# A change to a kernel

A Trainium2 kernel in raw Bass. Each change is traced through the code before it is run; then its result is given, and at the end why.

## The inputs

From the reference program:

~~~python
kernel_name = 'mk_vit_tower_cls_d1_tok_img256_r4_8f4661'
~~~

The reference program's inputs, by name, type and shape:

~~~text
x: float32 [2, 64, 64, 64]
cls_tok: float32 [1, 1, 64]
L0_tok_bases: float32 [64, 3]
L0_tok_W_spline: float32 [64, 192]
L0_tok_b_spline: float32 [64]
L0_tok_W_base: float32 [64, 64]
L0_tok_b_base: float32 [64]
L0_attn_w_qkv: float32 [192, 64]
L0_attn_w_proj: float32 [64, 64]
L0_attn_b_proj: float32 [64]
L0_attn_rel_table: float32 [169, 8]
L0_attn_rel_index: int32 [2401]
L0_ffn_Wr: float32 [64, 64]
L0_ffn_br: float32 [64]
L0_ffn_W1: float32 [64, 64, 128]
L0_ffn_b1: float32 [64, 128]
L0_ffn_W2: float32 [64, 128, 64]
L0_ffn_b2: float32 [64, 64]
~~~

## The kernel

This version passes the check below. Parts that the changes do not touch are left out, as marked.

~~~python
import struct
from contextlib import ExitStack
import concourse.bass as bass
from concourse import mybir
ALU = mybir.AluOpType
ACT = mybir.ActivationFunctionType
AX = mybir.AxisListType
F32 = mybir.dt.float32
BF16 = mybir.dt.bfloat16
I32 = mybir.dt.int32
U32 = mybir.dt.uint32
RMAX = bass.bass_isa.ReduceOp.max
P = 128
C = 64
H = 8
HD = C // H
NB = 3
B = 2
PATCHES = 64 * 64
N = PATCHES + 1
TQ = 114
CT = 4
CH = TQ * CT
NCH = 9
NT = NCH * CT
NP = NCH * CH
LASTX = PATCHES - (NCH - 1) * CH
KB = 33
KP = KB * P
KG = 3
NG = KB // KG
WS2 = 49
WIN0 = PATCHES - WS2
TABLE = 169
WIN_COLS = -(-WS2 * WS2 // P)
PARTS = 3
SROWS = PARTS * PARTS * HD
# ... lines 38 to 43 stand in the diff
B1_ROW = C
B2_ROW = 96
PACK = HID + C
BLOCKS = (B * NT * TQ * TOP + EXPERTS * (P - 1)) // P + 1
BLOCKS += -BLOCKS % 8
CAP_BLOCKS = -(-(B * NT * TQ + P) // P)
VOID = EXPERTS * CAP_BLOCKS
# ... lines 51 to 56 left out
def vit_layer(nc, ins, out):
    ctx = ExitStack()
    with ctx:
        def keep(name, shape, dt=F32):
            return ctx.enter_context(nc.sbuf_tensor(name, shape, dt))
        def dram(name, shape, dt=F32):
# ... lines 63 to 68 left out
        t["qk_parts"] = dram("qk_parts", (B, PARTS, P, NP), BF16)
        t["v_rows"] = dram("v_rows", (B, KP, C))
        t["q_squares"] = dram("q_squares", (B * H, NP))
        t["head_tops"] = dram("head_tops", (2, B * H))
        t["window_rows"] = dram("window_rows", (P * WIN_COLS, H))
        t["shift_parts"] = dram("shift_parts", (B * H, PARTS, NP), BF16)
        t["row_max"] = dram("row_max", (B * H, KP))
# ... lines 76 to 85 stand in the diff
        t["gates"] = keep("gates", [P, B * NT, TOP])
        t["ids"] = keep("ids", [P, EXPERTS])
        t["moved"] = keep("moved", [P, EXPERTS])
        t["blocks"] = dram("blocks", (2, BLOCKS), I32)
        route(nc, ins, t)
        run_experts(nc, ins, t)
        combine(nc, t, out)
def embed_and_project(nc, ins, t):
    ctx = ExitStack()
    with ctx:
        ctx.enter_context(nc.cleanup_on_exit())
        def sb(name, shape, dt=F32):
            return ctx.enter_context(nc.sbuf_tensor(name, shape, dt))
        def ps(name, shape, dt=F32):
            return ctx.enter_context(nc.psum_tensor(name, shape, dt))
        def sem(name):
            return nc.alloc_semaphore(name)
# ... lines 103 to 108 stand in the diff
        qkv_raw = sb("qkv_raw", [C, 3, C])
# ... lines 110 to 132 left out
        xn = sb("xn", [P, B, CT, C])
# ... lines 134 to 140 stand in the diff
        zeros = sb("zeros", [P, C])
        kn = sb("kn", [H, B, NCH])
        kmax = sb("kmax", [H, B])
        qn = sb("qn", [H, B, CH])
# ... lines 145 to 150 stand in the diff
        ps_t = ps("ps_t", [P, 512])
        ps_v = ps("ps_v", [P, 512])
        w_in, ident, turned, turned_out, consts = (sem(n) for n in ("w_in", "ident", "turned", "turned_out", "consts"))
        packed = sem("packed")
# ... lines 155 to 162 left out
        padded, cls_in, zeroed, v_pad, held, packed_raw = (
# ... lines 164 to 169 stand in the diff
        cls_row = ins["cls_tok"].rearrange("a b c -> (a b) c")
# ... lines 171 to 173 left out
        block = ctx.enter_context(nc.Block())
        def chunks(eng, body):
# ... lines 176 to 181 stand in the diff
                sp.dma_start(dst, src).then_inc(w_in, 16)
# ... lines 183 to 185 left out
            load(spl_raw[:], ins["L0_tok_W_spline"].rearrange("e (c k) -> e c k", k=NB))
            load(base_raw[:], ins["L0_tok_W_base"])
# ... lines 188 to 191 left out
            load(qkv_raw[:], ins["L0_attn_w_qkv"].rearrange("(s e) c -> e s c", s=3))
            load(proj_raw[:], ins["L0_attn_w_proj"])
            load(bias_spline[:], ins["L0_tok_b_spline"].partition_broadcast(P))
            load(bias_base[:], ins["L0_tok_b_base"].partition_broadcast(P))
            for half in range(2):
# ... lines 197 to 202 stand in the diff
            sp.wait_ge(zeroed, 1)
            for b in range(B):
                sp.dma_start(t["v_rows"][b, NP:KP, :], zeros[0:KP - NP, :]).then_inc(v_pad, 16)
            def store(c, n):
                for b in range(B):
                    sp.wait_ge(parts_done[b], after(c))
                    sp.sem_inc(held, 1)
                    sp.dma_start(t["qk_parts"][b][:, :, bass.ds(c * CH, CH)].rearrange("s p n -> p s n"),
# ... lines 211 to 213 left out
                    sp.dma_start(t["v_rows"][b][bass.ds(c * CH, CH), :].rearrange("(i p) e -> p i e", p=TQ),
                                 vout[0:TQ, b]).then_inc(v_out[b], 16)
# ... lines 216 to 221 stand in the diff
                sp.dma_start(t["head_tops"][0:1, b * H:b * H + H].rearrange("a h -> h a"), kmax[:, b:b + 1]).then_inc(tops_out, 16)
# ... lines 223 to 240 stand in the diff
                for s in (eps_done, rstd_done):
# ... lines 242 to 251 left out
            pool.dma_start(win_index[0:whole, :], index[0:whole * WIN_COLS].rearrange("(p r) -> p r", r=WIN_COLS)).then_inc(index_in, 16)
            pool.dma_start(win_index[whole:whole + 1, 0:WS2 * WS2 - whole * WIN_COLS],
                           index[whole * WIN_COLS:WS2 * WS2].rearrange("(p r) -> p r", p=1)).then_inc(index_in, 16)
            pool.wait_ge(index_in, 32)
            for r in range(WIN_COLS):
                nc.gpsimd.indirect_dma_start(out=win_bias[:, r, :], out_offset=None, in_=ins["L0_attn_rel_table"],
                                             in_offset=bass.IndirectOffsetOnAxis(ap=win_index[:, r:r + 1], axis=0)).then_inc(gathered, 16)
            nc.gpsimd.memset(heads_f[:], 1.0).then_inc(consts, 1)
            pool.wait_ge(consts, 2)
            nc.gpsimd.affine_select(out=heads_f[:], in_=heads_f[:], compare_op=ALU.is_ge, fill=0.0, base=0,
                                    pattern=[[-C, 2], [-HD, H]], channel_multiplier=1).then_inc(consts, 1)
            pool.wait_ge(consts, 3)
            nc.gpsimd.affine_select(out=heads_f[:], in_=heads_f[:], compare_op=ALU.is_ge, fill=0.0, base=HD - 1,
                                    pattern=[[C, 2], [HD, H]], channel_multiplier=-1).then_inc(consts, 1)
            def step(c, n):
                for b in range(B):
                    pool.wait_ge(var_done[b], after(c))
                    pool.sem_inc(held, 1)
                    nc.gpsimd.tensor_scalar(var_eps[0:TQ, b], variance[0:TQ, b], 1.0 / C, EPS, ALU.mult,
                                            ALU.add).then_inc(eps_done[b], 1)
# ... lines 272 to 278 stand in the diff
                for s in (feat_done, xnT_done, qk_done, qksq_done, v_done, qn_done):
                    act.sem_inc(s[b], 1)
# ... lines 281 to 287 stand in the diff
                    for f in range(2):
# ... lines 289 to 294 stand in the diff
                    nc.scalar.copy(xnT[:, b], ps_t[0:C, 0:CH]).then_inc(xnT_done[b], 1)
                    act.wait_ge(qk_ps[b], after(c))
                    act.wait_ge(parts_done[b], before(c))
                    act.wait_ge(qksq_done[b], before(c))
                    nc.scalar.activation(qk[:, b], ps_qk[:, b, 0:CH], ACT.Copy, scale=qscale[:]).then_inc(qk_done[b], 1)
                    act.wait_ge(qk_done[b], after(c))
                    act.wait_ge(n_ps[b], before(c))
                    nc.scalar.activation(qksq[:, b], qk[:, b], ACT.Square).then_inc(qksq_done[b], 1)
                    act.wait_ge(v_ps[b], after(c))
                    act.wait_ge(v_out[b], 16 * before(c))
                    nc.scalar.copy(vout[0:TQ, b].rearrange("p i e -> p (i e)"), ps_v[0:TQ, 0:CT * C]).then_inc(v_done[b], 1)
# ... lines 306 to 312 stand in the diff
                for s in (silu_done, h_done, sum_done, mean_done, centre_done, square_done, var_done, norm_done, hi_done,
                          rest1_done, mid_done, rest2_done, parts_done, kn_done):
                    dve.sem_inc(s[b], 1)
            nc.vector.memset(zeros[:], 0.0).then_inc(zeroed, 1)
# ... lines 317 to 322 stand in the diff
                nc.vector.tensor_copy(mix_raw[:, f, half, :], src).then_inc(packed_raw, 1)
# ... lines 324 to 326 left out
            nc.vector.memset(slope[C:P, 1:2], 1.0).then_inc(packed, 1)
            nc.vector.memset(qscale[C:P, :], 1.0)
            nc.vector.memset(qscale[0:C, :], float(HD) ** -0.5).then_inc(packed, 1)
            nc.vector.tensor_tensor(bias_e[:], bias_spline[:], bias_base[:], ALU.add).then_inc(packed, 1)
            nc.vector.tensor_reduce(table_max[:], table[:], AX.X, ALU.max).then_inc(packed, 1)
            dve.wait_ge(consts, 4)
            nc.vector.tensor_copy(heads_of[:], heads_f[:]).then_inc(packed, 1)
            for n, (dst, src) in enumerate(((mixT[:, 0, :], ps_t[:, 0:C]), (mixT[:, 1, :], ps_t[:, C:2 * C]),
                                            (qkvT[:, 0:C], ps_t[0:C, 2 * C:3 * C]), (qkvT[:, C:2 * C], ps_t[0:C, 3 * C:4 * C]),
                                            (qkvT[:, 2 * C:], ps_t[0:C, 4 * C:5 * C]), (wprojT[0:C], ps_t[0:C, 5 * C:6 * C]))):
                dve.wait_ge(turned, 1)
# ... lines 338 to 348 stand in the diff
                    dve.wait_ge(mixed[b], after(c))
                    dst = h[0:TQ, bass.ds(tile, full), :]
                    psv = ps_h[:, b, 0:CT * C].rearrange("p (i e) -> p i e", e=C)
                    over = bias_e[0:TQ].unsqueeze(1).to_broadcast([TQ, full, C])
                    last = nc.vector.tensor_tensor(dst, psv[0:TQ, 0:full], over, ALU.add)
                    if full < CT:
                        rows = n - full * TQ
# ... lines 356 to 365 left out
                    nc.vector.tensor_tensor(centred[0:TQ, b], tok, neg_mean[0:TQ, b].unsqueeze(2).to_broadcast([TQ, CT, C]),
                                            ALU.add).then_inc(centre_done[b], 1)
                    dve.wait_ge(centre_done[b], after(c))
# ... lines 369 to 379 stand in the diff
                    nc.vector.tensor_copy(qkp[:, b, 0], qk[:, b]).then_inc(hi_done[b], 1)
                    dve.wait_ge(hi_done[b], after(c))
                    nc.vector.tensor_tensor(rest1[:, b], qk[:, b], qkp[:, b, 0], ALU.subtract).then_inc(rest1_done[b], 1)
                    dve.wait_ge(rest1_done[b], after(c))
# ... lines 384 to 393 stand in the diff
            nc.vector.tensor_scalar(table_max[:], table_max[:], 0.0, None, ALU.max).then_inc(table_done, 1)
            dve.wait_ge(window_in, 16)
            nc.vector.tensor_copy(window[:], win_raw[:].rearrange("n m h -> n h m")).then_inc(table_done, 1)
        @block.tensor
        def _(pe):
# ... lines 399 to 408 left out
                nc.tensor.transpose(ps_t[0:C, C * (2 + s):C * (3 + s)], qkv_raw[:, s, :], eye)
# ... lines 410 to 416 stand in the diff
                    for i in range(CT):
                        rows = min(TQ, n - i * TQ)
                        for f in range(2):
# ... lines 420 to 425 stand in the diff
                    pe.sem_inc(held, 1)
                    for i in range(CT):
                        last = nc.tensor.transpose(ps_t[0:C, TQ * i:TQ * i + TQ], xn[0:TQ, b, i, :], identity[0:TQ, 0:TQ])
                    last.then_inc(xnT_ps[b], 1)
                    pe.wait_ge(xnT_done[b], after(c))
                    pe.wait_ge(qk_done[b], before(c))
                    nc.tensor.matmul(ps_qk[:, b, 0:CH], qkvT[:, 0:2 * C], xnT[:, b], start=True, stop=True).then_inc(qk_ps[b], 1)
                    pe.wait_ge(v_done[1 - b], after(c) if b else before(c))
                    for i in range(CT):
# ... lines 435 to 447 stand in the diff
        rows = slice(j * PARTS * HD, (j + 1) * PARTS * HD)
        of_q = parts[j:j + 1, bass.ds(head * HD, HD), :].to_broadcast([PARTS, HD, NP])
        sp.dma_start(q_stack[rows, 0:NP], of_q).then_inc(done, 16)
        of_k = parts[:, bass.ds(head * HD + C, HD), :]
        sp.dma_start(k_stack[rows, 0:NP], of_k).then_inc(done, 16)
    if with_shift:
        of_shift = t["shift_parts"][bass.ds(b * H + head, 1)].rearrange("a s n -> (a s) n")
        sp.dma_start(q_stack[SROWS:STACK, 0:NP], of_shift).then_inc(done, 16)
def settle_shifts(nc, ins, t):
    ctx = ExitStack()
    with ctx:
        ctx.enter_context(nc.cleanup_on_exit())
        def sb(name, shape, dt=F32):
            return ctx.enter_context(nc.sbuf_tensor(name, shape, dt))
        def sem(name):
            return nc.alloc_semaphore(name)
# ... lines 464 to 474 left out
        q_stack = sb("m_q_stack", [SROWS, KP], BF16)
        k_stack = sb("m_k_stack", [SROWS, NP], BF16)
# ... lines 477 to 480 left out
        loaded, scaled, rooted, raised, top_done, top_shared, wide_done, flagged = (sem(n) for n in (
            "loaded", "scaled", "rooted", "raised", "top_done", "top_shared", "wide_done", "flagged"))
        split, parts_out = sem("split"), sem("s_parts_out")
        prepared, placed, stack_in, piece_done, piece_read, tile_done, head_out, max_in = (sem(n) for n in (
            "prepared", "placed", "m_stack_in", "piece_done", "piece_read", "tile_done", "head_out", "max_in"))
        held = sem("s_held")
# ... lines 487 to 492 left out
        def _(sp):
            sp.dma_start(shift[:], t["q_squares"].rearrange("g (s n) -> (g s) n", n=COLS)).then_inc(loaded, 16)
            per = P // (B * H)
            for n, dst in enumerate((k_top, bias_top)):
                sp.dma_start(dst[:], t["head_tops"][n].unsqueeze(1).unsqueeze(2).to_broadcast([B * H, per, 1])).then_inc(loaded, 16)
            sp.wait_ge(flagged, 1)
            wide_bound = sp.value_load(general[0:1, 0:1], min_val=0, max_val=1)
            with sp.If(wide_bound > 0):
                sp.sem_inc(head_out, 16)
                sp.wait_ge(prepared, 1)
                with sp.Fori(0, B) as b:
                    with sp.Fori(0, H) as n:
                        sp.wait_ge(tile_done, (b * H + n) * KB + 1)
# ... lines 506 to 534 left out
        def _(dve):
# ... lines 536 to 547 left out
            with dve.If(wide_bound > 0):
# ... lines 549 to 551 left out
                with dve.Fori(0, B * H) as n:
                    with dve.Fori(0, KB) as i:
# ... lines 554 to 558 left out
                        dve.wait_ge(piece_read, (n * KB + i) * PIECES + PIECES + BANKS)
                        dve.wait_ge(head_out, 16 * n + 16)
                        dve.sem_inc(held, 1)
                        nc.vector.tensor_reduce(row_tops[:, bass.ds(i, 1)], row_top[:], AX.X, ALU.max).then_inc(tile_done, 1)
# ... lines 563 to 566 left out
            nc.vector.tensor_scalar(parts[:, 0, :], shift[:], -1.0, None, ALU.mult).then_inc(split, 1)
            dve.wait_ge(split, 1)
            nc.vector.scalar_tensor_tensor(out=rest1[:], in0=shift[:], scalar=-1.0, in1=parts[:, 0, :], op0=ALU.mult,
                                           op1=ALU.subtract).then_inc(split, 1)
            dve.wait_ge(split, 2)
            nc.vector.tensor_copy(parts[:, 1, :], rest1[:]).then_inc(split, 1)
            dve.wait_ge(split, 3)
            nc.vector.tensor_tensor(parts[:, 2, :], rest1[:], parts[:, 1, :], ALU.subtract).then_inc(split, 1)
        @block.tensor
        def _(pe):
            pe.wait_ge(flagged, 1)
            wide_bound = pe.value_load(general[0:1, 0:1], min_val=0, max_val=1)
            with pe.If(wide_bound > 0):
# ... lines 580 to 582 left out
                def tile(n, i, windowed):
                    for k in range(PIECES):
                        keys = CH if k < PIECES - 1 else N - (PIECES - 1) * CH
                        pe.wait_ge(piece_read, (n * KB + i) * PIECES + k + 1)
# ... lines 587 to 590 left out
                        if over:
                            at = WIN0 - k * CH
# ... lines 593 to 595 left out
                with pe.Fori(0, B) as b:
                    with pe.Fori(0, H) as hd:
                        n = pe.snap(b * H + hd)
                        pe.wait_ge(stack_in, n * (16 * 2 * PARTS) + 16 * 2 * PARTS)
# ... lines 600 to 607 left out
def attend(nc, ins, t):
    ctx = ExitStack()
    with ctx:
        ctx.enter_context(nc.cleanup_on_exit())
        def sb(name, shape, dt=F32):
            return ctx.enter_context(nc.sbuf_tensor(name, shape, dt))
        def sem(name):
# ... lines 615 to 621 stand in the diff
        V = HD + 1
        RING = 4
        ring_at = [g % 3 for g in range(GROUPS - RING)] + list(range(RING))
# ... lines 625 to 635 stand in the diff
        inverse = sb("inverse", [P, 2, CT, 1])
        gather_f = sb("gather_f", [P, V])
        gather = sb("gather", [P, V], BF16)
# ... lines 639 to 646 stand in the diff
            "parts_ready", "o_turned", "o_split", "o_inverted", "normed"))
        cleared = sem("cleared")
        a_held = sem("a_held")
        LOADS = 16 * 2 * (2 * PARTS + 1)
        STAGED = 4
# ... lines 652 to 667 stand in the diff
                        sp.wait_ge(scored, (((b * PER_IMAGE + j) * SLOTS + u) - 1) * PAIR_GROUPS + START)
# ... lines 669 to 676 stand in the diff
                pool.dma_start(v_all[:, b], t["v_rows"][b].rearrange("(k p) e -> p k e", p=P)).then_inc(v_in, 16)
            nc.gpsimd.memset(gather_f[:], 0.0).then_inc(gather_set, 1)
            for j in range(4):
                pool.wait_ge(gather_set, j + 1)
                nc.gpsimd.affine_select(out=gather_f[:], in_=gather_f[:], compare_op=ALU.not_equal, fill=1.0, base=-32 * j,
# ... lines 682 to 705 stand in the diff
                    for u in range(SLOTS):
                        pool.wait_ge(valued, (((b * PER_IMAGE + j) * SLOTS + u) - 1) * PAIR_GROUPS + START)
                        pool.sem_inc(a_held, 1)
                        for p in range(2):
                            head = j * 2 * SLOTS + 2 * u + p
                            nc.gpsimd.tensor_copy(v_head[u][p][:, :, 0:HD],
# ... lines 712 to 717 left out
        def _(act):
            nc.scalar.preload_act_table(ACT.Exp)
            with act.Fori(0, PAIRS * NCH) as k:
# ... lines 721 to 725 left out
# ... lines 726 to 753 stand in the diff
                with dve.Fori(0, PER_IMAGE) as j:
                    for u in range(SLOTS):
                        with dve.Fori(0, NCH) as c:
                            k = dve.snap(((b * PER_IMAGE + j) * SLOTS + u) * NCH + c)
                            for p in range(2):
                                dve.wait_ge(valued, k * GROUPS + (p + 1) * NG + START)
                                nc.vector.tensor_copy(o_parts[:, p, 0], ps_o[:, p, 0:CH]).then_inc(split[p], 1)
                                dve.wait_ge(split[p], k * 3 + 1)
                                nc.vector.tensor_tensor(o_rest[:, p], ps_o[:, p, 0:CH], o_parts[:, p, 0], ALU.subtract).then_inc(split[p], 1)
                                dve.wait_ge(split[p], k * 3 + 2)
                                nc.vector.tensor_copy(o_parts[:, p, 1], o_rest[:, p]).then_inc(split[p], 1)
                                dve.wait_ge(split[p], k * 3 + 3)
                                nc.vector.tensor_tensor(o_parts[:, p, 2], o_rest[:, p], o_parts[:, p, 1], ALU.subtract).then_inc(parts_ready[p], 1)
# ... lines 767 to 769 left out
                                nc.vector.reciprocal(inverse[0:TQ, p], sums[:, :, HD:V]).then_inc(inverted[p], 1)
# ... lines 771 to 775 left out
        def _(pe):
# ... lines 777 to 779 left out
            def scores(u, c, g, windowed):
                p, first = g // NG, g % NG * KG
                for s in range(KG):
# ... lines 783 to 785 left out
                    if over:
                        at = WIN0 - (NCH - 1) * CH
# ... lines 788 to 790 left out
            def values(u, g):
                p, first = g // NG, g % NG * KG
                for s in range(KG):
                    kb = first + s
                    at = 32 * (kb % 4)
# ... lines 796 to 798 left out
            def turn(p):
                for i in range(CT):
                    for part in range(PARTS):
                        last = nc.tensor.matmul(ps_o[0:TQ, p, CH + V * i:CH + V * i + V], o_parts[:, p, part, TQ * i:TQ * i + TQ],
                                                gather[:], start=part == 0, stop=part == PARTS - 1)
                last.then_inc(turned[p], 1)
            def body(turn_no, u, c, last_pair):
                k = (turn_no * SLOTS + u) * NCH + c
                ends = isinstance(c, int)
                for g in range(AHEAD, GROUPS + AHEAD):
# ... lines 809 to 820 left out
                    if g in FINISH:
                        p = 1 - FINISH.index(g)
                        pe.wait_ge(parts_ready[p], k + 1)
                        turn(p)
            def head_pair(turn_no, u, last_pair=False):
                pe.wait_ge(v_ready[u], (turn_no + 1) * STAGED)
                pe.sem_inc(a_held, 1)
                with pe.Fori(0, NCH - 1) as c:
# ... lines 829 to 835 stand in the diff
                scores(0, 0, g, False)
            with pe.Fori(0, TURNS - 1) as turn_no:
# ... lines 838 to 841 left out
            pe.wait_ge(parts_ready[1], PAIRS * NCH + 1)
            turn(1)
def tile_sems(sem, names):
    return [[sem(f"{n}{s}") for s in range(2)] for n in names]
def route(nc, ins, t):
    ctx = ExitStack()
    with ctx:
        ctx.enter_context(nc.cleanup_on_exit())
        def sb(name, shape, dt=F32):
            return ctx.enter_context(nc.sbuf_tensor(name, shape, dt))
        def ps(name, shape, dt=F32):
            return ctx.enter_context(nc.psum_tensor(name, shape, dt))
        def sem(name):
            return nc.alloc_semaphore(name)
# ... lines 856 to 925 left out
        step, ends_done, gap_done, weight_done, blocks_out, nothing_set, tails_out = (
            sem(n) for n in ("step", "ends_done", "gap_done", "weight_done", "blocks_out", "nothing_set", "tails_out"))
# ... lines 928 to 1181 left out
        def _(pe):
# ... lines 1183 to 1189 left out
            def project(i):
                for s in range(2):
                    pe.wait_ge(staged[s], after(i))
                    pe.wait_ge(aT_done[1 - s], after(i) if s else before(i))
                    pe.sem_inc(held, 1)
                    for x in range(CT):
                        last = nc.tensor.transpose(ps_a[:, TQ * x:TQ * x + TQ], attn_c[R, s, x, :], identity[R, R])
                    last.then_inc(aT_ps[s], 1)
                for s in range(2):
                    pe.wait_ge(aT_done[s], after(i))
                    pe.wait_ge(h_done[s], before(i))
                    pe.sem_inc(held, 1)
                    for x in range(CT):
                        last = nc.tensor.matmul(ps_p[R, s, C * x:C * x + C], aT[:, s, TQ * x:TQ * x + TQ], wprojT[:],
                                                start=True, stop=True)
                    last.then_inc(p_ps[s], 1)
            project(0)
            def body(i):
# ... lines 1208 to 1224 left out
                for s in range(2):
# ... lines 1226 to 1230 left out
                    for x in range(CT):
                        at = ps_r[R, s, EXPERTS * x:EXPERTS * x + EXPERTS]
# ... lines 1233 to 1239 left out
def run_experts(nc, ins, t):
    ctx = ExitStack()
    with ctx:
        ctx.enter_context(nc.cleanup_on_exit())
        def sb(name, shape, dt=F32):
            return ctx.enter_context(nc.sbuf_tensor(name, shape, dt))
        def ps(name, shape, dt=F32):
            return ctx.enter_context(nc.psum_tensor(name, shape, dt))
        def sem(name):
            return nc.alloc_semaphore(name)
        G = 4
        SLOTS = 4
# ... lines 1252 to 1311 left out
        def _(act):
            act.sem_inc(xT_done, FIRST)
            act.sem_inc(y_done, FIRST)
            def rows(i, g):
# ... lines 1316 to 1324 left out
            def weights(i, g):
# ... lines 1326 to 1381 left out
            nc.vector.tensor_copy(t["rows"][R].rearrange("p i k -> p (i k)"), place_f[R, 0]).then_inc(row_steps, 1)
        @block.tensor
        def _(pe):
            for w in (xT_ps, h_ps, y_ps):
                pe.sem_inc(w, FIRST)
            def turn(i, g):
                pe.wait_ge(x_in[g], 16 * G * i + 16 * G)
                pe.wait_ge(xT_done, made(i, g - 2))
                pe.sem_inc(held, 1)
                for x in range(G):
                    last = nc.tensor.transpose(ps_x[:, g % 2, P * x:P * x + P], xs[:, g, x, :], identity[:])
                last.then_inc(xT_ps, 1)
# ... lines 1394 to 1428 left out
def combine(nc, t, out):
    ctx = ExitStack()
    with ctx:
        ctx.enter_context(nc.cleanup_on_exit())
        def sb(name, shape, dt=F32):
            return ctx.enter_context(nc.sbuf_tensor(name, shape, dt))
        def sem(name):
            return nc.alloc_semaphore(name)
# ... lines 1437 to 1466 left out
        def _(sp):
            stores = 0
            for n in range(CHUNKS):
# ... lines 1470 to 1472 left out
                at = 1 + c * CH
# ... lines 1474 to 1498 left out
~~~

## The check

Each version is built for the chip and then run in the instruction-level simulator with its race detector on. The run must end, and the outputs must be finite and agree with the reference within bounds. A version can fail by a data race, a semaphore race, a deadlock, NaN or inf, wrong values, a read of memory that it has not written, or a refusal by the build. The simulator fills memory that was never written with NaN and refuses most reads of bytes that still belong to an earlier tile.

## Change 1, to the kernel above

~~~diff
--- before.py
+++ after.py
@@ -38,6 +38,7 @@
 STACK = SROWS + PARTS
 EPS = 1e-5
 TWO_ONES = struct.unpack('<f', struct.pack('<I', 0x3F803F80))[0]
+SLOTS = 2
 EXPERTS = 64
 TOP = 2
 HID = 128
@@ -76,10 +77,19 @@
         t["slot_x"] = dram("slot_x", (VOID + BLOCKS, P, C))
         t["slot_y"] = dram("slot_y", (P, BLOCKS, C))
         t["weights"] = dram("weights", (EXPERTS, P, PACK))
-        embed_and_project(nc, ins, t)
-        settle_shifts(nc, ins, t)
         t["attn"] = keep("attn", [P, B * NT, C])
-        attend(nc, ins, t)
+        t["voided"] = nc.alloc_semaphore("voided")
+        t["packed"] = nc.alloc_semaphore("packed_w")
+        with ExitStack() as stacks:
+            def pairs(name, shape, dt=F32):
+                return [[stacks.enter_context(nc.sbuf_tensor(f"{name}{u}{p}", shape, dt)) for p in range(2)] for u in range(SLOTS)]
+            t["q_stack"] = pairs("q_stack", [STACK, NP], BF16)
+            t["k_stack"] = pairs("k_stack", [STACK, KP], BF16)
+            t["v_head"] = pairs("v_head", [P, KB, HD + 1])
+            t["win_head"] = pairs("win_head", [WS2, P])
+            embed_and_project(nc, ins, t)
+            settle_shifts(nc, ins, t)
+            attend(nc, ins, t)
         t["at_f"] = keep("at_f", [P, B * NT, TOP])
         t["slots"] = keep("slots", [P, B * NT, TOP], I32)
         t["rows"] = keep("rows", [P, B * NT, TOP], I32)
@@ -103,6 +113,7 @@
         def pair(name):
             return [sem(f"{name}{b}") for b in range(B)]
         h, identity, wprojT, window = (t[k] for k in ("h", "identity", "wprojT", "window"))
+        k_stack, v_head, win_head = (t[k] for k in ("k_stack", "v_head", "win_head"))
         spl_raw = sb("spl_raw", [C, C, NB])
         base_raw = sb("base_raw", [C, C])
         mix_raw = sb("mix_raw", [C, 2, 2, C])
@@ -134,7 +145,6 @@
         xnT = sb("xnT", [C, B, CH])
         qk = sb("qk", [P, B, CH])
         rest1 = sb("rest1", [P, B, CH])
-        rest2 = sb("rest2", [P, B, CH])
         qksq = sb("qksq", [P, B, CH], BF16)
         qkp = sb("qkp", [P, B, PARTS, CH], BF16)
         vout = sb("vout", [P, B, CT, C])
@@ -145,6 +155,12 @@
         win_index = sb("win_index", [P, WIN_COLS], I32)
         win_bias = sb("win_bias", [P, WIN_COLS, H])
         win_raw = sb("win_raw", [WS2, WS2, H])
+        VOIDS = BLOCKS // (NCH - 1)
+        assert VOIDS * (NCH - 1) == BLOCKS and EXPERTS % (NCH - 1) == 0
+        void = sb("void", [P, VOIDS * C])
+        b2_in = sb("b2_in", [EXPERTS, C])
+        b2_rest = sb("b2_rest", [EXPERTS, C])
+        b2_parts = sb("b2_parts", [EXPERTS, PARTS, C], BF16)
         ps_h = ps("ps_h", [P, B, 512])
         ps_qk = ps("ps_qk", [P, B, 512])
         ps_n = ps("ps_n", [H, 2, 512])
@@ -164,6 +180,7 @@
             sem(n) for n in ("padded", "cls_in", "zeroed", "v_pad", "held", "packed_raw"))
         kmax_done, table_done, tops_out = (sem(n) for n in ("kmax_done", "table_done", "tops_out"))
         qn_out = pair("qn_out")
+        ones_set, attn_set, void_set, b2_loaded, b2_split = (sem(n) for n in ("ones_set", "attn_set", "void_set", "b2_loaded", "b2_split"))
         index_clear, index_in, gathered, rows_out, window_in = (
             sem(n) for n in ("index_clear", "index_in", "gathered", "rows_out", "window_in"))
         xflat = ins["x"].rearrange("b c a w -> b c (a w)")
@@ -176,6 +193,12 @@
             with eng.Fori(0, NCH - 1) as c:
                 body(c, CH)
             body(NCH - 1, LASTX)
+        def pipelined(eng, head, turn, tail):
+            head(0, CH)
+            with eng.Fori(0, NCH - 2) as c:
+                turn(c, CH)
+            turn(NCH - 2, LASTX)
+            tail(NCH - 1)
         @block.sync
         def _(sp):
             def load(dst, src):
@@ -197,6 +220,7 @@
                 sp.dma_start(x2[C * half:C * half + C, 1, :], xflat[1]).then_inc(x_in[1], 16)
             with nc.allow_non_contiguous_dma(reason="a table of 169 x 8, once"):
                 load(table[:], ins["L0_attn_rel_table"].rearrange("r h -> h r"))
+            sp.dma_start(b2_in[:], ins["L0_ffn_b2"]).then_inc(b2_loaded, 16)
             sp.wait_ge(padded, 1)
             for b in range(B):
                 sp.dma_start(h[CLS_ROW:CLS_ROW + 1, b * NT + NT - 1, :], cls_row).then_inc(cls_in, 16)
@@ -216,6 +240,12 @@
                     sp.wait_ge(qn_done[b], after(c))
                     sp.sem_inc(held, 1)
                     sp.dma_start(t["q_squares"][b * H:b * H + H, bass.ds(c * CH, CH)], qn[:, b]).then_inc(qn_out[b], 16)
+            sp.wait_ge(gathered, 16 * WIN_COLS)
+            sp.dma_start(t["window_rows"].rearrange("(p r) h -> p (r h)", p=P),
+                         win_bias[:].rearrange("p r h -> p (r h)")).then_inc(rows_out, 16)
+            sp.wait_ge(rows_out, 16)
+            sp.dma_start(win_raw[:].rearrange("n m h -> n (m h)"),
+                         t["window_rows"][0:WS2 * WS2, :].rearrange("(n m) h -> n (m h)", m=WS2)).then_inc(window_in, 16)
             chunks(sp, store)
             sp.wait_ge(kmax_done, B)
             for b in range(B):
@@ -223,18 +253,13 @@
             sp.wait_ge(table_done, 1)
             for b in range(B):
                 sp.dma_start(t["head_tops"][1:2, b * H:b * H + H].rearrange("a h -> h a"), table_max[:]).then_inc(tops_out, 16)
-            sp.wait_ge(gathered, 16 * WIN_COLS)
-            sp.dma_start(t["window_rows"].rearrange("(p r) h -> p (r h)", p=P),
-                         win_bias[:].rearrange("p r h -> p (r h)")).then_inc(rows_out, 16)
-            sp.wait_ge(rows_out, 16)
-            sp.dma_start(win_raw[:].rearrange("n m h -> n (m h)"),
-                         t["window_rows"][0:WS2 * WS2, :].rearrange("(n m) h -> n (m h)", m=WS2)).then_inc(window_in, 16)
             sp.wait_ge(v_pad, 16 * B)
             for b in range(B):
                 sp.wait_ge(parts_out[b], 16 * (NCH + 1))
                 sp.wait_ge(v_out[b], 16 * (NCH + 1))
                 sp.wait_ge(qn_out[b], 16 * (NCH + 1))
             sp.wait_ge(tops_out, 16 * 2 * B)
+            sp.wait_ge(attn_set, 2 * SLOTS)
         @block.gpsimd
         def _(pool):
             for b in range(B):
@@ -272,7 +297,24 @@
                     pool.wait_ge(eps_done[b], after(c))
                     nc.gpsimd.tensor_tensor(out=rstd[0:TQ, b], in0=var_eps[0:TQ, b], in1=power[0:TQ],
                                             op=ALU.pow).then_inc(rstd_done[b], 1)
-            chunks(pool, step)
+            packs, packed_w, voided = t["weights"], t["packed"], t["voided"]
+            each = EXPERTS // (NCH - 1)
+            def prepare(c):
+                blocks = t["slot_x"][bass.ds(c * VOIDS + VOID, VOIDS)]
+                pool.dma_start(blocks.rearrange("k p c -> p k c"), void[:].rearrange("p (k c) -> p k c", c=C)).then_inc(voided, 16)
+                pool.dma_start(packs[bass.ds(c * each, each), B1_ROW:P, 0:HID].rearrange("e r c -> r e c"),
+                               void[0:P - B1_ROW, 0:each * HID].rearrange("r (e c) -> r e c", c=HID)).then_inc(voided, 16)
+                for columns, rows, name in ((slice(0, HID), slice(0, C), "L0_ffn_W1"), (slice(HID, PACK), slice(0, P), "L0_ffn_W2")):
+                    pool.dma_start(packs[bass.ds(c * each, each), rows, columns], ins[name][bass.ds(c * each, each)]).then_inc(packed_w, 16)
+            pool.wait_ge(void_set, 1)
+            with pool.Fori(0, NCH - 1) as c:
+                step(c, CH)
+                prepare(c)
+            step(NCH - 1, LASTX)
+            pool.wait_ge(voided, 16 * 2 * (NCH - 1))
+            pool.wait_ge(b2_split, 4)
+            pool.dma_start(packs[:, B1_ROW:B1_ROW + 1, 0:HID], ins["L0_ffn_b1"].unsqueeze(1)).then_inc(packed_w, 16)
+            pool.dma_start(packs[:, B2_ROW:B2_ROW + PARTS, 0:C // 2], b2_parts[:].bitcast(F32)).then_inc(packed_w, 16)
         @block.scalar
         def _(act):
             for b in range(B):
@@ -281,7 +323,7 @@
             act.wait_ge(packed, 2)
             for b in range(B):
                 act.wait_ge(x_in[b], 32)
-            def step(c, n):
+            def head(c, n):
                 for b in range(B):
                     act.wait_ge(mixed[b], before(c))
                     act.wait_ge(silu_done[b], before(c))
@@ -289,6 +331,7 @@
                         last = nc.scalar.activation(feat[:, b, f, 0:n], x2[:, b, bass.ds(c * CH, n)], ACT.Sigmoid,
                                                     scale=slope[:, f:f + 1])
                     last.then_inc(feat_done[b], 1)
+            def tail(c):
                 for b in range(B):
                     act.wait_ge(xnT_ps[b], after(c))
                     act.wait_ge(v_ps[b], before(c))
@@ -306,7 +349,11 @@
                     act.wait_ge(n_ps[b], after(c))
                     act.wait_ge(qn_out[b], 16 * before(c))
                     nc.scalar.copy(qn[:, b], ps_n[:, 0, 0:CH]).then_inc(qn_done[b], 1)
-            chunks(act, step)
+            def turn(c, n):
+                head(c + 1, n)
+                tail(c)
+            nc.scalar.preload_act_table(ACT.Sigmoid)
+            pipelined(act, head, turn, tail)
         @block.vector
         def _(dve):
             for b in range(B):
@@ -317,6 +364,28 @@
             for b in range(B):
                 last = nc.vector.memset(h[96:TQ, b * NT + NT - 1, :], 0.0)
             last.then_inc(padded, 1)
+            for u in range(SLOTS):
+                for p in range(2):
+                    nc.vector.memset(k_stack[u][p][C:STACK, 0:NP].bitcast(F32), TWO_ONES)
+                    nc.vector.memset(k_stack[u][p][:, NP:KP], 0.0)
+            for u in range(SLOTS):
+                for p in range(2):
+                    nc.vector.memset(v_head[u][p][:, 0:KB - 1, HD:HD + 1], 1.0).then_inc(ones_set, 1)
+                    nc.vector.memset(v_head[u][p][:, KB - 1, HD:HD + 1], 0.0).then_inc(ones_set, 1)
+                    nc.vector.memset(win_head[u][p][:], 0.0).then_inc(ones_set, 1)
+            dve.wait_ge(ones_set, 12)
+            for u in range(SLOTS):
+                for p in range(2):
+                    nc.vector.memset(v_head[u][p][0:1, KB - 1, HD:HD + 1], 1.0).then_inc(attn_set, 1)
+            nc.vector.memset(void[:], 0.0).then_inc(void_set, 1)
+            dve.wait_ge(b2_loaded, 16)
+            nc.vector.tensor_copy(b2_parts[:, 0], b2_in[:]).then_inc(b2_split, 1)
+            dve.wait_ge(b2_split, 1)
+            nc.vector.tensor_tensor(b2_rest[:], b2_in[:], b2_parts[:, 0], ALU.subtract).then_inc(b2_split, 1)
+            dve.wait_ge(b2_split, 2)
+            nc.vector.tensor_copy(b2_parts[:, 1], b2_rest[:]).then_inc(b2_split, 1)
+            dve.wait_ge(b2_split, 3)
+            nc.vector.tensor_tensor(b2_parts[:, 2], b2_rest[:], b2_parts[:, 1], ALU.subtract).then_inc(b2_split, 1)
             dve.wait_ge(w_in, 16 * LOADS)
             for f, half, src in ((0, 0, spl_raw[:, :, 0]), (0, 1, spl_raw[:, :, 1]), (1, 0, spl_raw[:, :, 2]),
                                  (1, 1, base_raw[:])):
@@ -338,11 +407,12 @@
                 nc.vector.tensor_copy(dst, src).then_inc(turned_out, 1)
             dve.wait_ge(padded, 1)
             dve.wait_ge(packed, 5)
-            def step(c, n):
+            def silu(c, n):
                 for b in range(B):
                     dve.wait_ge(feat_done[b], after(c))
                     nc.vector.tensor_tensor(feat[C:P, b, 1, 0:n], feat[C:P, b, 1, 0:n], x2[C:P, b, bass.ds(c * CH, n)],
                                             ALU.mult).then_inc(silu_done[b], 1)
+            def tokens(c, n):
                 for b in range(B):
                     tile = b * NT + c * CT
                     full = n // TQ
@@ -369,11 +439,13 @@
                     nc.vector.tensor_tensor(square[0:TQ, b], centred[0:TQ, b], centred[0:TQ, b], ALU.mult).then_inc(square_done[b], 1)
                     dve.wait_ge(square_done[b], after(c))
                     nc.vector.tensor_reduce(variance[0:TQ, b], square[0:TQ, b], AX.X, ALU.add).then_inc(var_done[b], 1)
+            def normalise(c):
                 for b in range(B):
                     dve.wait_ge(rstd_done[b], after(c))
                     dve.wait_ge(xnT_ps[b], before(c))
                     nc.vector.tensor_tensor(xn[0:TQ, b], centred[0:TQ, b], rstd[0:TQ, b].unsqueeze(2).to_broadcast([TQ, CT, C]),
                                             ALU.mult).then_inc(norm_done[b], 1)
+            def split(c):
                 for b in range(B):
                     dve.wait_ge(qk_done[b], after(c))
                     dve.wait_ge(parts_out[b], 16 * before(c))
@@ -384,10 +456,25 @@
                     nc.vector.tensor_copy(qkp[:, b, 1], rest1[:, b]).then_inc(mid_done[b], 1)
                     dve.wait_ge(mid_done[b], after(c))
                     nc.vector.tensor_tensor(qkp[:, b, 2], rest1[:, b], qkp[:, b, 1], ALU.subtract).then_inc(parts_done[b], 1)
+            def longest(c):
+                for b in range(B):
                     dve.wait_ge(n_ps[b], after(c))
                     dve.sem_inc(held, 1)
                     nc.vector.tensor_reduce(kn[:, b, bass.ds(c, 1)], ps_n[:, 1, 0:CH], AX.X, ALU.max).then_inc(kn_done[b], 1)
-            chunks(dve, step)
+            def head(c, n):
+                silu(c, n)
+                tokens(c, n)
+                normalise(c)
+            def turn(c, n):
+                silu(c + 1, n)
+                split(c)
+                longest(c)
+                tokens(c + 1, n)
+                normalise(c + 1)
+            def tail(c):
+                split(c)
+                longest(c)
+            pipelined(dve, head, turn, tail)
             for b in range(B):
                 dve.wait_ge(kn_done[b], after(NCH - 1))
                 nc.vector.tensor_reduce(kmax[:, b:b + 1], kn[:, b], AX.X, ALU.max).then_inc(kmax_done, 1)
@@ -410,7 +497,7 @@
             nc.tensor.transpose(ps_t[0:C, 5 * C:6 * C], proj_raw[:], eye).then_inc(turned, 1)
             pe.wait_ge(turned_out, TURNS)
             pe.wait_ge(packed, 5)
-            def step(c, n):
+            def mix(c, n):
                 for b in range(B):
                     pe.wait_ge(silu_done[b], after(c))
                     pe.wait_ge(h_done[b], before(c))
@@ -420,6 +507,7 @@
                             last = nc.tensor.matmul(ps_h[0:rows, b, C * i:C * i + C], feat[:, b, f, TQ * i:TQ * i + rows],
                                                     mixT[:, f, :], start=(f == 0), stop=(f == 1))
                     last.then_inc(mixed[b], 1)
+            def project(c):
                 for b in range(B):
                     pe.wait_ge(norm_done[b], after(c))
                     pe.wait_ge(xnT_done[1 - b], after(c) if b else before(c))
@@ -435,13 +523,22 @@
                         last = nc.tensor.matmul(ps_v[0:TQ, C * i:C * i + C], xnT[:, b, TQ * i:TQ * i + TQ], qkvT[:, 2 * C:],
                                                 start=True, stop=True)
                     last.then_inc(v_ps[b], 1)
+            def squares(c):
+                for b in range(B):
                     pe.wait_ge(qksq_done[b], after(c))
                     pe.wait_ge(qn_done[1 - b], after(c) if b else before(c))
                     pe.wait_ge(kn_done[1 - b], after(c) if b else before(c))
                     for w in range(2):
                         last = nc.tensor.matmul(ps_n[:, w, 0:CH], heads_of[:, w, :], qksq[:, b], start=True, stop=True)
                     last.then_inc(n_ps[b], 1)
-            chunks(pe, step)
+            def turn(c, n):
+                project(c)
+                mix(c + 1, n)
+                squares(c)
+            def tail(c):
+                project(c)
+                squares(c)
+            pipelined(pe, mix, turn, tail)
 def load_stack(sp, t, b, head, q_stack, k_stack, with_shift, done):
     parts = t["qk_parts"][b] if isinstance(b, int) else t["qk_parts"][bass.ds(b, 1)].rearrange("a s r n -> (a s) r n")
     for j in range(PARTS):
@@ -615,7 +712,6 @@
             return nc.alloc_semaphore(name)
         def pair(name):
             return [sem(f"{name}{n}") for n in range(2)]
-        SLOTS = 2
         GROUPS = 2 * NG
         PAIRS = B * H // 2
         PER_IMAGE = H // 2 // SLOTS
@@ -625,11 +721,8 @@
         back = [next(d for d in range(1, GROUPS + 1) if ring_at[(g - d) % GROUPS] == ring_at[g]) for g in range(GROUPS)]
         AHEAD = 2
         FINISH = (6, 17)
-        q_stack = [[sb(f"q_stack{u}{p}", [STACK, NP], BF16) for p in range(2)] for u in range(SLOTS)]
-        k_stack = [[sb(f"k_stack{u}{p}", [STACK, KP], BF16) for p in range(2)] for u in range(SLOTS)]
+        q_stack, k_stack, v_head, win_head = (t[k] for k in ("q_stack", "k_stack", "v_head", "win_head"))
         v_all = sb("v_all", [P, B, KB, C])
-        v_head = [[sb(f"v_head{u}{p}", [P, KB, V]) for p in range(2)] for u in range(SLOTS)]
-        win_head = [[sb(f"win_head{u}{p}", [WS2, P]) for p in range(2)] for u in range(SLOTS)]
         probs = sb("probs", [P, RING, KG, CH])
         o_rest = sb("o_rest", [P, 2, CH])
         o_parts = sb("o_parts", [P, 2, PARTS, CH], BF16)
@@ -639,8 +732,7 @@
         identity, attn = t["identity"], t["attn"]
         ps_s = ctx.enter_context(nc.psum_tensor("ps_scores", [P, 2, KG, 512], F32))
         ps_o = ctx.enter_context(nc.psum_tensor("ps_out", [P, 2, 512], F32))
-        stacks_set, v_in, ones_set, win_set, gather_set = (sem(n) for n in (
-            "stacks_set", "v_in", "ones_set", "win_set", "gather_set"))
+        v_in, gather_set = sem("v_in"), sem("gather_set")
         stack_in, v_ready = pair("stack_in"), pair("v_ready")
         scored, exped, valued = sem("scored"), sem("exped"), sem("valued")
         parts_ready, turned, split, inverted, normed = (pair(n) for n in (
@@ -652,16 +744,9 @@
         PAIR_GROUPS = NCH * GROUPS
         TURNS = PAIRS // SLOTS
         START = PAIR_GROUPS + RING
-        void = sb("void", [P, 16 * C])
-        b2_in = sb("b2_in", [EXPERTS, C])
-        b2_rest = sb("b2_rest", [EXPERTS, C])
-        b2_parts = sb("b2_parts", [EXPERTS, PARTS, C], BF16)
-        void_set, b2_loaded, b2_split, voided, packed = (sem(n) for n in ("void_set", "b2_loaded", "b2_split", "voided", "packed_w"))
-        VOIDS = BLOCKS // 16 + -(-(P - B1_ROW - 1) // 8)
         block = ctx.enter_context(nc.Block())
         @block.sync
         def _(sp):
-            sp.wait_ge(stacks_set, 8)
             with sp.Fori(0, B) as b:
                 with sp.Fori(0, PER_IMAGE) as j:
                     for u in range(SLOTS):
@@ -669,8 +754,8 @@
                         sp.sem_inc(a_held, 1)
                         for p in range(2):
                             load_stack(sp, t, b, j * 2 * SLOTS + 2 * u + p, q_stack[u][p], k_stack[u][p], True, stack_in[u])
-            sp.wait_ge(packed, 16 * 4)
-            sp.wait_ge(voided, 16 * VOIDS)
+            sp.wait_ge(t["voided"], 16 * 2 * (NCH - 1))
+            sp.wait_ge(t["packed"], 16 * (2 * (NCH - 1) + 2))
         @block.gpsimd
         def _(pool):
             for b in range(B):
@@ -682,24 +767,7 @@
                                         pattern=[[-1, V]], channel_multiplier=1).then_inc(gather_set, 1)
             pool.wait_ge(gather_set, 5)
             nc.gpsimd.tensor_copy(gather[:], gather_f[:]).then_inc(gather_set, 1)
-            pool.dma_start(b2_in[:], ins["L0_ffn_b2"]).then_inc(b2_loaded, 16)
-            pool.wait_ge(void_set, 1)
-            for v in range(BLOCKS // 16):
-                pool.dma_start(t["slot_x"][VOID + 16 * v:VOID + 16 * v + 16].rearrange("k p c -> p k c"),
-                               void[:].rearrange("p (k c) -> p k c", c=C)).then_inc(voided, 16)
-            packs = t["weights"]
-            for at in range(B1_ROW + 1, P, 8):
-                n = min(8, P - at)
-                pool.dma_start(packs[:, at:at + n, 0:HID],
-                               void[0:EXPERTS, 0:n * HID].rearrange("e (r c) -> e r c", c=HID)).then_inc(voided, 16)
-            pool.dma_start(packs[:, 0:C, 0:HID], ins["L0_ffn_W1"]).then_inc(packed, 16)
-            pool.dma_start(packs[:, B1_ROW:B1_ROW + 1, 0:HID], ins["L0_ffn_b1"].unsqueeze(1)).then_inc(packed, 16)
-            pool.dma_start(packs[:, :, HID:PACK], ins["L0_ffn_W2"]).then_inc(packed, 16)
-            pool.wait_ge(voided, 16 * VOIDS)
-            pool.wait_ge(b2_split, 4)
-            pool.dma_start(packs[:, B2_ROW:B2_ROW + PARTS, 0:C // 2], b2_parts[:].bitcast(F32)).then_inc(packed, 16)
             pool.wait_ge(v_in, 16 * B)
-            pool.wait_ge(ones_set, 12)
             pool.sem_inc(a_held, 1)
             with pool.Fori(0, B) as b:
                 with pool.Fori(0, PER_IMAGE) as j:
@@ -726,28 +794,6 @@
         def _(dve):
             for p in range(2):
                 dve.sem_inc(normed[p], 1)
-            for u in range(SLOTS):
-                for p in range(2):
-                    nc.vector.memset(k_stack[u][p][C:STACK, 0:NP].bitcast(F32), TWO_ONES).then_inc(stacks_set, 1)
-                    nc.vector.memset(k_stack[u][p][:, NP:KP], 0.0).then_inc(stacks_set, 1)
-            for u in range(SLOTS):
-                for p in range(2):
-                    nc.vector.memset(v_head[u][p][:, 0:KB - 1, HD:V], 1.0).then_inc(ones_set, 1)
-                    nc.vector.memset(v_head[u][p][:, KB - 1, HD:V], 0.0).then_inc(ones_set, 1)
-                    nc.vector.memset(win_head[u][p][:], 0.0).then_inc(ones_set, 1)
-            dve.wait_ge(ones_set, 12)
-            for u in range(SLOTS):
-                for p in range(2):
-                    nc.vector.memset(v_head[u][p][0:1, KB - 1, HD:V], 1.0).then_inc(win_set, 1)
-            nc.vector.memset(void[:], 0.0).then_inc(void_set, 1)
-            dve.wait_ge(b2_loaded, 16)
-            nc.vector.tensor_copy(b2_parts[:, 0], b2_in[:]).then_inc(b2_split, 1)
-            dve.wait_ge(b2_split, 1)
-            nc.vector.tensor_tensor(b2_rest[:], b2_in[:], b2_parts[:, 0], ALU.subtract).then_inc(b2_split, 1)
-            dve.wait_ge(b2_split, 2)
-            nc.vector.tensor_copy(b2_parts[:, 1], b2_rest[:]).then_inc(b2_split, 1)
-            dve.wait_ge(b2_split, 3)
-            nc.vector.tensor_tensor(b2_parts[:, 2], b2_rest[:], b2_parts[:, 1], ALU.subtract).then_inc(b2_split, 1)
             nc.vector.memset(ps_o[:], 0.0).then_inc(cleared, 1)
             nc.vector.memset(o_parts[:, 1], 0.0).then_inc(parts_ready[1], 1)
             with dve.Fori(0, B) as b:
@@ -829,7 +875,6 @@
                     body(turn_no, u, c, last_pair)
                 body(turn_no, u, NCH - 1, last_pair)
             pe.wait_ge(gather_set, 6)
-            pe.wait_ge(win_set, 2 * SLOTS)
             pe.wait_ge(cleared, 1)
             pe.wait_ge(stack_in[0], LOADS)
             for g in range(AHEAD):
~~~

### Trace

1. Hunks in order.
- Constants: `SLOTS = 2` moves to module level.
- `vit_layer`: the stacks (`q_stack`, `k_stack`, `v_head`, `win_head`) are allocated around the three phases, and the `voided` and `packed_w` semaphores outside them.
- `embed_and_project` allocations: `rest2` goes; `void`, `b2_in`, `b2_rest`, `b2_parts` and five semaphores come.
- `pipelined` helper: head, a `Fori` over `NCH - 2`, a last turn, a tail.
- sync: the `b2_in` load, the window gather moved before `chunks(sp, store)`, and a wait on `attn_set`.
- gpsimd: voids and weight packs go into the chunk loop.
- scalar: step split into `head` and `tail`.
- vector: memsets and the b2 split moved in; step split into five functions.
- tensor: step split into `mix`, `project`, `squares`; `ps_t`, `ps_qk`, `ps_v`, `ps_n`, `ps_h`.
- `attend`: the moved allocations, memsets, DMAs and waits are removed.

2. Sizes. CH = 114*4 = 456, NCH = 9, NP = 4104, KP = 4224. BLOCKS = (2*36*114*2 + 64*127)//128 + 1 = 24544//128 + 1 = 192, a multiple of 8. VOIDS = 24, 24*8 = 192, and 64 % 8 = 0, so the assert holds. `void` has 24*64 = 1536 columns; `each*HID` = 8*128 = 1024 fits. The four stack sets take 4*(8208 + 8448 + 1188 + 512) = 73424 bytes per partition. Several allocation lines of this phase are left out, so the total cannot be formed. No refusal shows.

3. Does any name lose its buffer? The printed split uses only `rest1` and `qkp`, so dropping `rest2` leaves no printed reader; `rest2_done` is only a semaphore. `run_experts` binds its own `SLOTS = 4`. Closed.

4. Weights. The void DMA writes rows 64..127, columns 0..127; W1 rows 0..63, columns 0..127; W2 columns 128..191. These are disjoint. The b1 row and the b2 rows overlap the void, and `pool.wait_ge(voided, 16 * 2 * (NCH - 1))` precedes both; that is 256, the count of 16 DMAs. `packed_w` reaches 16*(16 + 2) = 288, the value waited for in `attend`. The counts close.
The `b2_parts` DMA has no explicit wait on completion before the phase ends, so unless the block's exit waits for it, its SBUF source could be reused while it is read. How the block's exit treats outstanding DMAs is not printed, and the addresses cannot be formed. This stays possible only.

5. Does the early `sp.wait_ge(gathered, 16 * WIN_COLS)` block the stores? The printed gathers stand in the gpsimd stream before its chunk steps and wait on `index_in`, which gpsimd's own DMAs raise. The b2 load precedes the `padded` wait, so the vector engine's `b2_loaded` wait is met. No cycle there on the printed lines.

6. Semaphore arithmetic. The compute engines preset their per-chunk semaphores by 1 (`act.sem_inc(s[b], 1)`), and sync ends on `16 * (NCH + 1)` = 160. The helper lines are left out, but this agrees with `after(c)` = c + 2 and `before(c)` = c + 1, that is, "this chunk done" and "previous chunk done".

7. The prologue. ACT `head(0, CH)` writes feat(0); DVE `silu(0)` raises silu_done; PE `mix(0)` raises mixed; DVE `tokens(0)` and `normalise(0)` follow, with gpsimd giving rstd. norm_done(0) is raised for both images. ACT's first turn runs `head(1)`: it waits for mixed(0) and silu_done(0), both met. DVE runs `silu(1)` on feat_done(1), then waits in `split(0)` for qk_done[0]. PE enters `turn(0)`, whose first call is `project(0)`.

8. Does the ACT order inside `tail` still match the PE order? The ACT lines from `for b in range(B):` to the qn copy run without a gap: diff lines 292 to 294, printed 295 to 305, diff 306 on. One loop body for image b is thus: wait xnT_ps, copy xnT, wait qk_ps, copy qk, square it, wait v_ps, copy vout, then `act.wait_ge(n_ps[b], after(c))`, then copy qn. The hunk adds only `def tail(c):` above the existing loop; no second `for b` is put before the n_ps wait. ACT therefore takes image 0 through its n_ps wait before it touches image 1.

9. The PE order after the change. Formerly one loop held projection and squares of the same image, so n_ps[0] came before image 1's transposes. The new `+            def squares(c):` with `+                for b in range(B):` splits that loop. PE now runs project(c) for b = 0 and b = 1, then `mix(c + 1, n)`, then squares for b = 0 and 1.

10. Trip c = 0 by hand.
- PE, b = 0: norm_done[0] met; `xnT_done[1]` at `before(0)` = 1 met by preset; transposes into `ps_t`, xnT_ps[0] = 2.
- ACT, b = 0: copies xnT, xnT_done[0] = 2.
- PE: qk matmul, qk_ps[0] = 2; `v_done[1]` at 1 met; v matmuls, v_ps[0] = 2.
- ACT: qk_done[0] = 2, qksq_done[0] = 2, v_done[0] = 2. Then it waits for `n_ps[0]` at `after(0)` = 2, while the preset is 1.
- PE, b = 1: norm_done[1] met; `xnT_done[0]` at 2 met; transposes of image 1, xnT_ps[1] = 2. Then `pe.wait_ge(xnT_done[b], after(c))` with b = 1 needs xnT_done[1] = 2.

xnT_done[1] = 2 is raised only by ACT's `nc.scalar.copy(xnT[:, b], ...)` for b = 1, which stands behind ACT's wait on n_ps[0]. n_ps[0] = 2 is raised only by `squares(0)`, which stands behind PE's wait on xnT_done[1].

11. Could another engine raise either? The printed increments of `xnT_done` are the ACT preset and that copy; of `n_ps`, the squares matmul, beside a preset. Could PE reach the squares early? The Trainium skill, on the tensor engine page, states that only LDWEIGHTS is pulled ahead and that MATMULs stay in program order; a semaphore wait in PE's stream is not passed by later matmuls. The Trainium skill's PSUM page describes the ScalarE queue as strict FIFO, so image 1's copy does not pass image 0's wait. The cycle holds on every schedule.

12. The rest stops behind it. DVE finishes `split(0)` for image 0 on qk_done[0], then waits on qk_done[1], which ACT never reaches. Sync and gpsimd starve in turn: var_done(1) never comes since `tokens(1)` is behind. Nothing breaks the cycle.

13. Remaining places, briefly. The stack memsets sit two phases before their loads, with sync waiting for `attn_set` at 4, and later increments on the same engine stand behind them. `attend` lost `stacks_set`, `ones_set` and `win_set` together with every printed wait on them. None of this is met first.

14. Ranking. The certain fault is the PE/ACT cycle in chunk 0: ACT image 0 waits for n_ps[0], PE image 1 waits for xnT_done[1]. The outstanding `b2_parts` read is only possible and lies at the end of a phase that is never finished. The forecast is a deadlock in the first turn of `embed_and_project`.

Verdict before the run: it deadlocks (chance of passing: 3 in 100).

### Result

The version deadlocked.

~~~text
DeadlockException: Deadlock detected!
simulate(): machine quiescent with 5 timeline(s) still parked — deadlock:
  Core 0: ACT waits for PE, PE waits for ACT.
  The program has branches, so an instruction said to be still to come may never run.
  Core 0: ACT is stuck at I-378 (EventSemaphore, just before kernel.py:351): n_ps0 (Sem142) is 1 and must be >= 2. PE I-920 (Matmult, kernel.py:532) would add 1, but comes 27 instructions after I-887, where PE is stuck; 2 more instructions would add to it.
  Core 0: PE is stuck at I-887 (EventSemaphore, just before kernel.py:520): xnT_done1 (Sem137) is 1 and must be >= 2. ACT I-382 (TensorCopy, kernel.py:338) would add 1, but comes 3 instructions after I-378, where ACT is stuck; 2 more instructions would add to it.
  Core 0: SP is stuck at I-104 (EventSemaphore, just before kernel.py:242): qn_done0 (Sem150) is 1 and must be >= 2. ACT I-379 (TensorCopy, kernel.py:351) would add 1, but comes 1 instruction after I-378, where ACT is stuck; 2 more instructions would add to it.
  Core 0: PL is stuck at I-252 (EventSemaphore, just before kernel.py:295): var_done0 (Sem126) is 2 and must be >= 3. DVE I-687 (TensorReduce, kernel.py:441) would add 1, but comes 18 instructions after I-643, where DVE is stuck; 1 more instruction would add to it.
  Core 0: DVE is stuck at I-643 (EventSemaphore, just before kernel.py:452): qk_done1 (Sem145) is 1 and must be >= 2. ACT I-386 (Activation, kernel.py:342) would add 1, but comes 5 instructions after I-378, where ACT is stuck; 2 more instructions would add to it.
~~~

## Trying a fix

Steps 8 to 10 found this cycle: ACT at I-378 waits for `n_ps0`, which is 1 and must be 2; PE at I-887 waits for `xnT_done1`, likewise 1 against 2. A second image loop in ACT's `tail`, matching `squares`, removes it and keeps PE's new order.

~~~diff
--- before.py
+++ after.py
@@ -347,4 +347,5 @@
                     act.wait_ge(v_out[b], 16 * before(c))
                     nc.scalar.copy(vout[0:TQ, b].rearrange("p i e -> p (i e)"), ps_v[0:TQ, 0:CT * C]).then_inc(v_done[b], 1)
+                for b in range(B):
                     act.wait_ge(n_ps[b], after(c))
                     act.wait_ge(qn_out[b], 16 * before(c))
~~~

ACT now finishes `xnT`, `qk`, `qksq` and `vout` of both images before it waits for either `n_ps`. PE can finish `project(c)`, run `mix(c + 1, n)` and reach `squares(c)`, whose waits for image 1 are met by ACT's and DVE's image 0. Buffer waits keep their counts and no space is added. What remains is a hidden fault behind the deadlock, chiefly the read of `b2_parts` at the phase's end; its addresses likely stay clear. Chance of passing: 80 in 100.

The patched version passed the check.

The run confirms that the cycle is gone, and no second fault appeared; the patched version was not run on a chip. The patch cures the fault. It gives up image 0's `qn` copy ahead of image 1's `xnT` copy, an order that PE's new loops forbid.

The forecast's "before it waits for either `n_ps`" holds only for `after(c)`: the square waits at `before(c)`. Image 1's squares also need ACT's own `qksq_done[1]`. "Likely stay clear" guessed at left-out allocations.

## Why change 1 failed

The rule is that two in-order engines deadlock when each stands at a wait whose increment lies behind the other's wait. It follows from the program order of both streams and from the counts. Before the change, PE's one loop issued image 0's squares before image 1's transposes, the order in which ACT's loop asked for them.

On a chip. It would hang too (not run): the waits are in the code, and the Trainium skill's hang page names unsatisfiable semaphore waits as a usual cause.

The trace in hindsight. The forecast of the trace was right. Step 10 decided it, with 8 and 9 giving the two engine orders. Step 3's "uses only `rest1` and `qkp`" leaves out `qk`, which the split also reads, but its point that nothing printed reads `rest2` stands. Step 6 inferred `after(c)` = c + 2 and `before(c)` = c + 1 from left-out helpers; the message's "must be >= 2" in chunk 0 and, for `var_done0`, "is 2 and must be >= 3" bear out `after(c)` for chunks 0 and 1; for `before(c)` the message shows only chunk 0: PE had passed image 0's wait on `xnT_done[1]`, and ACT image 0's wait on `n_ps[0]` ahead of the square, each with the count at 1. Steps 2 and 5 rested partly on left-out lines; the build and the completed run of the patched version agree with them. The doubt of step 4, the `b2_parts` read at the phase's end, is not settled for a chip: the patched version has the same DMA and passed the simulator.

To carry over. When a per-image loop on one engine is split into several loops, check each partner engine's loop over the same images: a wait on the later part, left inside its unsplit loop, can hold back the next image's earlier part and close a cycle.
